# A change to a kernel

A Trainium2 kernel in raw Bass. Each change is traced through the code before it is run; then its result is given, and at the end why.

## The inputs

The reference program's inputs, by name, type and shape:

~~~text
L0_attn_x: float32 [2, 1024, 256]
L0_attn_wq: float32 [256, 256]
L0_attn_wk: float32 [256, 256]
L0_attn_wv: float32 [256, 256]
L0_attn_wo: float32 [256, 256]
L0_attn_fq1_w: float32 [16, 16]
L0_attn_fq1_b: float32 [16]
L0_attn_fq2_w: float32 [16, 16]
L0_attn_fq2_b: float32 [16]
L0_attn_fk1_w: float32 [16, 16]
L0_attn_fk1_b: float32 [16]
L0_attn_fk2_w: float32 [16, 16]
L0_attn_fk2_b: float32 [16]
L0_attn_norm_w: float32 [16]
L0_ffn_ln1_w: float32 [256]
L0_ffn_wq: float32 [256, 2048]
L0_ffn_wk: float32 [256, 512]
L0_ffn_wv: float32 [256, 512]
L0_ffn_wo: float32 [2048, 256]
L0_ffn_ln2_w: float32 [256]
L0_ffn_gate_w: float32 [256, 8]
L0_ffn_w1: float32 [8, 256, 1024]
L0_ffn_w2: float32 [8, 1024, 256]
L0_ffn_w3: float32 [8, 256, 1024]
~~~

## The kernel

This version passes the check below. Parts that the changes do not touch are left out, as marked.

~~~python
from contextlib import ExitStack
import concourse.bass as bass
from concourse import mybir
F32 = mybir.dt.float32
F32R = mybir.dt.float32r
BF16 = mybir.dt.bfloat16
U32 = mybir.dt.uint32
ALU = mybir.AluOpType
ACT = mybir.ActivationFunctionType
AX = mybir.AxisListType
P = 128
D = 256
KB = D // P
BATCH, SEQ = 2, 1024
NT = BATCH * SEQ // P
# ... lines 16 to 18 left out
NH, NKV, DH = 32, 8, 64
G = NH // NKV
E, F = 8, 1024
FB = F // P
TOPK = 2
UR = 3
FIRST = 9
FULL, MIXED = 24, 3
NS = FIRST + FULL + MIXED
UNIT = P // 2
LOADS = FULL + 2 * MIXED
RUN = LOADS // UR
FOUND = FULL + 3 * MIXED
PLAN = ["F"] * 7 + (["M"] + ["F"] * 6) * 2 + ["M"] + ["F"] * 5
AGAIN = 4
SETTLED = NS - AGAIN
# ... lines 35 to 42 left out
ROWS = 4
# ... lines 44 to 46 left out
STEP_ITEM = ["H0", "H1", "H2", "V2", "F0", "F1", "F2", "V1"]
def item_of(t):
    n, ct = divmod(t, TB)
    kind, i = STEP_ITEM[ct]
# ... lines 51 to 70 left out
def expert_slots():
    slots, fulls, load, mixed = [((x,), x % UR * (FIRST // UR) + x // UR) for x in range(FIRST)], [0] * UR, FIRST, 0
    for kind in PLAN:
# ... lines 74 to 82 left out
SLOTS = expert_slots()
UNIT_OF_LOAD = {x - FIRST: 2 * (column - FIRST) + side for loads, column in SLOTS[FIRST:] for side, x in enumerate(loads)}
UNIT_RUNS = sum(i < UR or UNIT_OF_LOAD[i] != UNIT_OF_LOAD[i - UR] + 2 for i in range(LOADS))
ADDED = [0]
# ... lines 87 to 90 left out
def build(nc, a, out):
    ctx = ExitStack()
    with ctx:
        def sb(name, shape, dt=F32):
            return ctx.enter_context(nc.sbuf_tensor(name, shape, dt))
# ... lines 96 to 113 left out
        def S(name):
            if name not in sems:
                sems[name] = ctx.enter_context(nc.semaphore(name))
            return sems[name]
        bank = [ctx.enter_context(nc.psum_tensor(f"bank{i}", [P, 512], F32)) for i in range(4)]
        wide = ctx.enter_context(nc.psum_tensor("wide", [P, 4, 512], F32))
        x_all = sb("x_all", [P, NT, D])
        acc = sb("acc", [P, NT, D])
# ... lines 122 to 194 left out
        vt = sb("vt", [P, 2, TB, DH])
# ... lines 196 to 236 left out
        full = sb("full", [P, 2, E, NT])
# ... lines 238 to 251 left out
        prod = sb("prod", [P, TOPK, BATCH, E, TB])
# ... lines 253 to 258 left out
        slotei = sb("slotei", [1, FIRST + LOADS], mybir.dt.int32)
# ... lines 260 to 262 left out
        freshi = sb("freshi", [1, FIRST + LOADS], mybir.dt.int32)
        hundreds = sb("hundreds", [P, 2, NT])
        unitno = sb("unitno", [1, FIRST + LOADS])
        restart = sb("restart", [P, E, TB])
        C = TOPK * NT
# ... lines 268 to 279 left out
        torow = sb("torow", [P, NS + MIXED], U32)
# ... lines 281 to 285 left out
        tileno = sb("tileno", [P, NT], BF16)
        token1 = sb("token1", [P, 1])
        nowhere = sb("nowhere", [P, 1])
        relu = [spare[:, i * 4 * P:(i + 1) * 4 * P] for i in range(2)]
        gated = spare[:, 8 * P:(8 + FB) * P].rearrange("p (f c) -> p f c", f=FB)
        xs_sb = [spare[:, (16 + KB * u) * P:(16 + KB * (u + 1)) * P] for u in range(UR)]
# ... lines 292 to 297 stand in the diff
            def sb_early(name, shape, dt):
                return early.enter_context(nc.sbuf_tensor(name, shape, dt))
            khi = sb_early("khi", [P, 3 * HALF], F32R)
            klo = sb_early("klo", [P, 3 * HALF], F32R)
            qhl = sb_early("qhl", [P, G, 3 * HALF], F32R)
        gturn = sb("gturn", [P, FB, P])
# ... lines 304 to 308 left out
        wpart = sb("wpart", [P, FOUND])
        shifted = sb("shifted", [P, MIXED])
        wshifted = sb("wshifted", [P, MIXED])
        passed = sb("passed", [1, LOADS, 2 * E])
# ... lines 313 to 318 stand in the diff
        last_rstd = sb("last_rstd", [P, AGAIN])
        y_sb = [sb(f"y_sb{u}", [P, D]) for u in range(UR)]
        first_hT = spare[:, 0:KB * TB * P].rearrange("p (k n) -> p k n", k=KB)
        first_places = wq_g[:].rearrange("p i k n -> p (i k n)").bitcast(BF16).rearrange("p (c x) -> p c x", c=TOPK * TB)
# ... lines 323 to 329 left out
        def _(sp):
            for n, w in enumerate(("wq", "wk", "wv", "wo")):
                sp.dma_start(wnat[:, n], a[f"L0_attn_{w}"].rearrange("(k p) d -> p k d", p=P)).then_inc(S("wnat_loaded"), 16)
            for t, w in ((ln1, "ln1_w"), (ln2, "ln2_w")):
                for k in range(KB):
                    sp.dma_start(t[:, k:k + 1], a[f"L0_ffn_{w}"][k * P:(k + 1) * P].rearrange("(e o) -> e o", o=1)).then_inc(S("ln_loaded"), 16)
            sp.dma_start(gate[:], a["L0_ffn_gate_w"].rearrange("(k p) e -> p k e", p=P)).then_inc(S("ln_loaded"), 16)
# ... lines 337 to 340 left out
            def load_group(g):
                sp.dma_start(wq_g[:, g % 2], wq_v[:, :, g * (G * DH):(g + 1) * (G * DH)]).then_inc(S(f"w_loaded{g % 2}"), 16)
                sp.dma_start(wkv_g[:, g % 2, :, 0:DH], wk_v[:, :, g * DH:(g + 1) * DH]).then_inc(S(f"w_loaded{g % 2}"), 16)
                sp.dma_start(wkv_g[:, g % 2, :, DH:2 * DH], wv_v[:, :, g * DH:(g + 1) * DH]).then_inc(S(f"w_loaded{g % 2}"), 16)
            load_group(0)
            load_group(1)
            sp.wait_ge(S("ao_psum"), TB)
            for u in range(2):
                for g in range(NKV):
# ... lines 350 to 355 stand in the diff
            w1_v = a["L0_ffn_w1"].rearrange("e (k p) f -> p e k f", p=P)
            w3_v = a["L0_ffn_w3"].rearrange("e (k p) f -> p e k f", p=P)
            w2_v = a["L0_ffn_w2"].rearrange("e (f p) d -> p e f d", p=P)
            h_v = hbuf[0:NT * P].rearrange("(t p) d -> p t d", p=P)
            t_v = tbuf.rearrange("(t p) d -> p t d", p=P)
            sp.wait_ge(S("acc_done"), BATCH * NKV * TB - TB)
            sp.dma_start(h_v[:, 0:TB], acc[:, 0:TB]).then_inc(S("h_stored"), 16)
            def store_rows(i):
                sp.wait_ge(S("t_ready"), i + 1)
                rows = rT_all[:, i % 2, i // 2 * SEQ:(i // 2 + 1) * SEQ].rearrange("p (t c) -> p t c", t=4)
                sp.dma_start(t_v[:, i * 4:(i + 1) * 4], rows).then_inc(S("t_stored"), 16)
            def load_w1(u, e, fresh):
                sp.dma_start(w1_e[u], w1_v[:, bass.ds(e, 1)].rearrange("p o k f -> p (o k) f"), cond=fresh != 0).then_inc(S(f"w1_loaded{u}"), 16)
            def load_w3(u, e, fresh):
                sp.dma_start(w3_e[u], w3_v[:, bass.ds(e, 1)].rearrange("p o k f -> p (o k) f"), cond=fresh != 0).then_inc(S(f"w3_loaded{u}"), 16)
            def load_w2(u, e, fresh):
                sp.dma_start(w2_e[u], w2_v[:, bass.ds(e, 1)].rearrange("p o f d -> p (o f) d"), cond=fresh != 0).then_inc(S(f"w2_loaded{u}"), 16)
            store_rows(0)
            store_rows(1)
            sp.wait_ge(S("slots_known"), 1)
            for load in range(FIRST):
                u = load % UR
                slot = u * (FIRST // UR) + load // UR
                e = sp.value_load(slotei[0:1, slot:slot + 1], min_val=0, max_val=E - 1)
                fresh = sp.value_load(freshi[0:1, slot:slot + 1], min_val=0, max_val=1)
                if load == 0:
                    sp.wait_ge(S("pT_psum"), blocks_before(TILES - 1))
                if load == 2:
                    sp.wait_ge(S("o2_psum"), TILES)
                if load >= UR:
                    sp.wait_ge(S(f"load_used{u}"), load // UR)
                load_w1(u, e, fresh)
                if load == 1:
                    sp.wait_ge(S("o2_psum"), TILES - 1)
                load_w3(u, e, fresh)
                if load == 0:
                    sp.wait_ge(S("pT_psum"), blocks_before(TILES))
                load_w2(u, e, fresh)
                if load == 2:
                    sp.wait_ge(S("acc_done"), BATCH * NKV * TB)
                    sp.dma_start(h_v[:, TB:NT], acc[:, TB:NT]).then_inc(S("h_stored"), 16)
                if load == 7:
# ... lines 398 to 404 stand in the diff
                    e = sp.value_load(slotei[0:1, bass.ds(slot, 1)], min_val=0, max_val=E - 1)
                    fresh = sp.value_load(freshi[0:1, bass.ds(slot, 1)], min_val=0, max_val=1)
# ... lines 407 to 415 stand in the diff
        def _(gp):
            nc.gpsimd.memset(ident[:], 0.0).then_inc(S("constants_ready"), 1)
            nc.gpsimd.memset(tri[:], 1.0).then_inc(S("constants_ready"), 1)
# ... lines 419 to 423 left out
            nc.gpsimd.iota(hundreds[:, 0], [[P, NT]], base=0, channel_multiplier=0,
                           allow_small_or_imprecise_dtypes=True).then_inc(S("constants_ready"), 1)
            nc.gpsimd.iota(hundreds[:, 1], [[P, NT]], base=UNIT, channel_multiplier=0,
# ... lines 427 to 431 left out
            nc.gpsimd.iota(tileno[:], [[1, NT]], base=0, channel_multiplier=0,
                           allow_small_or_imprecise_dtypes=True).then_inc(S("constants_ready"), 1)
            nc.gpsimd.iota(token1[:], [[0, 1]], base=1, channel_multiplier=1,
                           allow_small_or_imprecise_dtypes=True).then_inc(S("constants_ready"), 1)
            nc.gpsimd.iota(nowhere[:], [[0, 1]], base=NT * P + 1, channel_multiplier=1,
                           allow_small_or_imprecise_dtypes=True).then_inc(S("constants_ready"), 1)
# ... lines 438 to 443 stand in the diff
                                    pattern=[[-1, P]], channel_multiplier=1).then_inc(S("constants_ready"), 1)
            nc.gpsimd.affine_select(out=tri[:], in_=tri[:], compare_op=ALU.is_ge, fill=0.0, base=0,
                                    pattern=[[1, P]], channel_multiplier=-1).then_inc(S("constants_ready"), 1)
# ... lines 447 to 450 left out
            nc.gpsimd.memset(starts[:, FIRST:FIRST + LOADS:RUN], 1.0).then_inc(S("constants_ready"), 1)
            gp.wait_ge(S("constants_ready"), 23)
            nc.gpsimd.affine_select(out=headmask[:], in_=headmask[:], compare_op=ALU.is_ge, fill=0.0, base=DK - 1,
                                    pattern=[[DK, HB]], channel_multiplier=-1).then_inc(S("constants_ready"), 1)
            nc.gpsimd.tensor_copy(rep[:], ident[0:DK, 0:DK].rearrange("p (o e) -> p o e", o=1).to_broadcast([DK, HB, DK])).then_inc(S("constants_ready"), 1)
            nc.gpsimd.memset(vp[:], 0.0).then_inc(S("constants_ready"), 1)
            nc.gpsimd.memset(state[:], 0.0).then_inc(S("constants_ready"), 1)
            gp.wait_ge(S("constants_ready"), NCONST - 3)
            nc.gpsimd.tensor_scalar(bd[:], headmask[:].rearrange("p (h o) -> p h o", o=1).to_broadcast([P, HB, DK]), 1.0 / DK, None, ALU.mult).then_inc(S("constants_ready"), 1)
            nc.gpsimd.tensor_tensor(rowpairs[:], headmask[:, 0:2 * HR], headmask[:, 2 * HR:4 * HR], ALU.add).then_inc(S("constants_ready"), 1)
            gp.wait_ge(S("constants_ready"), NCONST - 1)
# ... lines 462 to 464 left out
            for u in range(UR):
                at = 0
                while at < RUN:
                    first = UNIT_OF_LOAD[at * UR + u]
                    run = 1
                    while at + run < RUN and UNIT_OF_LOAD[(at + run) * UR + u] == first + 2 * run:
                        run += 1
                    nc.gpsimd.iota(unitno[:, FIRST + u * RUN + at:FIRST + u * RUN + at + run], [[2, run]], base=first, channel_multiplier=0,
                                   allow_small_or_imprecise_dtypes=True).then_inc(S("constants_ready"), 1)
                    at += run
            def power(i, n, dst, src, asked, given):
                gp.wait_ge(S(asked), i + 1)
                nc.gpsimd.tensor_tensor(dst, src, neghalf[:].to_broadcast([P, n]), ALU.pow).then_inc(S(given), 1)
            def x_power(part):
                gp.wait_ge(S("ve_x"), part + 1)
                dst = x_part(hrstd, part)
                nc.gpsimd.tensor_tensor(dst, x_part(hve, part), neghalf[:].rearrange("p (o t) -> p o t", o=1).to_broadcast(dst.shape), ALU.pow).then_inc(S("rstd_x"), 1)
            x_power(0)
            def pair_step(s):
                front, mid, back = s < TB, 1 <= s <= TB, 2 <= s <= TB + 1
                if back:
                    power(s - 2, BATCH, rstds["ao"], ves["ao"], "ve_ao", "rstd_ao")
                    gp.wait_ge(S("aon_ready"), s - 1)
                    xb = x_pairs(x_all, s - 2)
                    nc.gpsimd.tensor_tensor(xb, xb, aon, ALU.add).then_inc(S("x1_ready"), 1)
                if mid and s < TB:
                    gp.wait_ge(S("o_psum"), s)
                    gp.wait_ge(S("kvt_ready"), s)
                    nc.gpsimd.tensor_tensor(state, state, kvt, ALU.add).then_inc(S("state_ready"), 1)
                if front:
                    gp.wait_ge(S("qT_ready"), s + 1)
                    if s:
                        gp.wait_ge(S("scores1"), 2 * s - 1)
                    nc.gpsimd.tensor_tensor(qx[:, 0].rearrange("p b h c -> p h b c"), qT[:, 0].rearrange("p (o b) c -> p o b c", o=1).to_broadcast([P, HR, BATCH, P]),
                                            rowmask[:].rearrange("p (h o q) -> p h o q", o=1, q=1).to_broadcast([P, HR, BATCH, P]), ALU.mult).then_inc(S("qx0_ready"), 1)
# ... lines 500 to 504 left out
            def double(n, half):
                i = n * 2 + half
                cols = slice(place_in_half(n, half), place_in_half(n, half) + HALF)
                gp.wait_ge(S("khi_ready"), i + 1)
                if i:
                    gp.wait_ge(S("k_doubled"), i)
                nc.gpsimd.tensor_copy(khi[DH:P, cols], khi[0:DH, cols]).then_inc(S("khi_doubled"), 1)
                gp.wait_ge(S("khi_doubled"), i + 1)
                gp.wait_ge(S("klo_ready"), i + 1)
                nc.gpsimd.tensor_copy(klo[DH:P, cols], klo[0:DH, cols]).then_inc(S("k_doubled"), 1)
            for s in range(TB + 2):
                pair_step(s)
                if s == TB - 1:
                    gp.wait_ge(S("v_psum"), TB)
                    nc.gpsimd.memset(causal, 0.0).then_inc(S("causal_ready"), 1)
                    gp.wait_ge(S("causal_ready"), 1)
                    nc.gpsimd.affine_select(out=causal[:, SEQ - P:SEQ], in_=causal[:, SEQ - P:SEQ], compare_op=ALU.is_ge, fill=MASKED, base=0,
                                            pattern=[[-1, P]], channel_multiplier=1).then_inc(S("causal_ready"), 1)
                if s == TB:
                    gp.wait_ge(S("rstd_y"), TB - 1)
                    double(0, 0)
                    gp.wait_ge(S("k_doubled"), 1)
# ... lines 527 to 530 left out
            gp.wait_ge(S("k_doubled"), 2 * NSEQ)
            power(0, TB, hrstd[:, 0:TB], hve[:, 0:TB], "ve_h", "rstd_h")
            def gather(e):
                u, slot = e % UR, SLOTS[e][1]
# ... lines 535 to 546 stand in the diff
                gather(e)
            gp.wait_ge(S("rows_ready"), 2)
            gp.wait_ge(S("h_stored"), 32)
            for e in range(NS):
                u = e % UR
                parts, slot = SLOTS[e]
                if e == 2:
                    power(1, TB, hrstd[:, TB:NT], hve[:, TB:NT], "ve_h", "rstd_h")
                if e + UR == FIRST:
                    gp.wait_ge(S("t_stored"), 16 * 4)
                    gp.wait_ge(S("rows_ready"), 3)
                if e + UR < NS:
                    gp.wait_ge(S("sT_psum"), e + 1)
                    gather(e + UR)
                if e == FIRST:
                    gp.wait_ge(S("rows_ready"), 4)
# ... lines 563 to 583 stand in the diff
                    if e:
                        gp.wait_ge(S("added"), ADDED[e] + 16 * side)
                    nc.gpsimd.indirect_dma_start(out=hbuf, out_offset=bass.IndirectOffsetOnAxis(ap=torow[:, column:column + 1], axis=0),
                                                 in_=y_sb[u][:], in_offset=None, compute_op=ALU.add).then_inc(S("added"), 16)
            gp.wait_ge(S("stored"), 16 * (NT // 2))
            for i in range(AGAIN):
                column = SLOTS[SETTLED + i][1]
                gp.wait_ge(S("final_ready"), i + 1)
                if i:
                    gp.wait_ge(S("final_stored"), 16 * i)
                nc.gpsimd.indirect_dma_start(out=out.rearrange("b s d -> (b s) d"), out_offset=bass.IndirectOffsetOnAxis(ap=torow[:, column:column + 1], axis=0),
                                             in_=hrow[i][:], in_offset=None, bounds_check=NT * P - 1, oob_is_err=False, compute_op=ALU.bypass).then_inc(S("final_stored"), 16)
            gp.wait_ge(S("final_stored"), 16 * AGAIN)
        @block.scalar
        def _(act):
            x_tiles = x_all[:].rearrange("p (b t) d -> p b t d", b=BATCH)
# ... lines 600 to 620 left out
            def evacuate_features():
                for n in range(4):
                    act.wait_ge(S("wfeat_psum"), n + 1)
                    nc.scalar.copy(wfeat[:, n], wide[:, n, :].rearrange("p (k d) -> p k d", k=KB)).then_inc(S("wfeat_ready"), 1)
            def whole(x):
                return x.rearrange("p k b c -> p (k b c)")
            def normal_x(s):
# ... lines 628 to 630 left out
                xt, nmrs, stds = x_pairs(x_all, s), x_pairs_of(xnmr, s), x_pairs_of(hrstd, s)
# ... lines 632 to 634 left out
            def pair_step(s):
# ... lines 636 to 691 left out
                if back:
                    tile = x_pairs(acc, s - 2)
                    act.wait_ge(S("y_ready"), s - 1)
# ... lines 695 to 741 left out
            def evacuate_rows(i):
                act.wait_ge(S("hT_psum"), i + 1)
                nc.scalar.copy(hT_part(2 * i, 2), bank_of(f"rows{i}").rearrange("p (k c) -> p k c", k=KB)).then_inc(S("hT0_ready"), 1)
# ... lines 745 to 796 left out
            def root(q):
                cols = slice(4 * q, 4 * q + 4)
                act.wait_ge(S("mean_f"), q + 1)
                nc.scalar.activation(hve[:, cols], hmean[:, cols, 1], ACT.Sqrt, bias=eps[:, 0:1]).then_inc(S("std_f"), 1)
            def root_of(i):
                act.wait_ge(S("mean_f"), 4 + i + 1)
                nc.scalar.activation(last_std[:, i:i + 1], last_mean[:, i, 1:2], ACT.Sqrt, bias=eps[:, 0:1]).then_inc(S("std_f"), 1)
            def normal_h(q):
                act.wait_ge(S("nmr_ready"), q + 1)
                for i in range(4 * q, 4 * q + 4):
                    ins = nc.scalar.activation(acc[:, i], acc[:, i], ACT.Identity, scale=hrstd[:, i:i + 1], bias=nmr[:, i:i + 1])
                    if i % 2:
                        ins.then_inc(S("fn_ready"), 1)
            evacuate_slot(0, 1)
            for e in range(NS):
                u = e % UR
                parts, slot = SLOTS[e]
                for half in range(2):
                    act.wait_ge(S("up_psum"), e * 2 + half + 1)
# ... lines 816 to 845 stand in the diff
                if e == 0 or e == FIRST:
                    act.wait_ge(S("weights_known"), 1 if e == 0 else 2)
                if e >= UR:
                    act.wait_ge(S("added"), ADDED[e - UR + 1])
                nc.scalar.activation(y_sb[u][:], bank[u][:, 0:D], ACT.Copy, scale=wrow[:, slot:slot + 1]).then_inc(S(f"y_ready{u}"), 1)
# ... lines 851 to 855 left out
                        scale_row(TB + (e - 3) * 4 + i)
                if e == 4:
                    exponent_of_second(1)
# ... lines 859 to 864 stand in the diff
        def _(v):
            def tiles_of(part):
                return [i for i in range(NT) if (i % TB > 0) == part]
            def x_statistics(part, tiles, loaded):
                v.wait_ge(S(loaded), 16 * BATCH)
                for i in tiles:
                    ins = nc.vector.bn_stats(stf[:, i], x_all[:, i])
# ... lines 872 to 889 left out
            for n in range(4):
                ins = nc.vector.tensor_tensor(fdiagT[:, n], bank[0][:, n * DK:(n + 1) * DK].rearrange("p (o e) -> p o e", o=1).to_broadcast([P, HB, DK]),
                                              headmask[:].rearrange("p (h o) -> p h o", o=1).to_broadcast([P, HB, DK]), ALU.mult)
# ... lines 893 to 907 left out
            def mask(s, half):
                k, jj = half // 2, half % 2
                v.wait_ge(S("scores1"), 2 * s + k + 1)
                nc.vector.tensor_tensor(sm[:, k, 2 * jj:2 * jj + 2].rearrange("p j b h c -> p (j b h) c"),
                                        wide[:, 2 * jj:2 * jj + 2].rearrange("p a (h c) -> p (a h) c", c=P),
                                        tri[:].rearrange("p (o c) -> p o c", o=1).to_broadcast([P, HB, P]), ALU.mult).then_inc(S("sm_ready"), 1)
            def pair_step(s):
# ... lines 915 to 962 left out
                if back:
# ... lines 964 to 966 left out
                    ins.then_inc(S("y_ready"), 1)
# ... lines 968 to 974 left out
                if back:
                    v.wait_ge(S("yss_ready"), i)
                    nc.vector.tensor_scalar(ves["y"], ysum[:], 1.0 / D, EPS, ALU.mult, ALU.add).then_inc(S("ve_y"), 1)
# ... lines 978 to 990 left out
            def low_part(item):
# ... lines 992 to 998 left out
                elif i == 0:
                    v.wait_ge(S("khi_ready"), n * 2 + half + 1)
                    v.wait_ge(S("vT_ready"), n * 2 + half + 1)
                    nc.vector.tensor_tensor(klo[0:DH, at:at + HALF], src[0:DH], khi[0:DH, at:at + HALF].bitcast(F32), ALU.subtract).then_inc(S("klo_ready"), 1)
# ... lines 1003 to 1027 left out
            def step(ins):
                steps[0] += 1
                ins.then_inc(S("router_steps"), 1)
                v.wait_ge(S("router_steps"), steps[0])
            def over_tiles(x):
                return x.rearrange("p (e o) -> p e o", o=1).to_broadcast([P, E, TB])
            def over_all(x):
                return x.rearrange("p (b e o) -> p b e o", b=1, o=1).to_broadcast([P, BATCH, E, TB])
            def over_slots(x, n):
                return x.rearrange("p (c o) -> p c o", o=1).to_broadcast([P, x.shape[1], n])
            def tiles_in(s):
                return slice(s * TB, (s + 1) * TB)
            def take_rows(i):
                v.wait_ge(S("hT_psum"), i + 1)
                nc.vector.tensor_copy(hT_part(2 * i, 2), bank_of(f"rows{i}").rearrange("p (k c) -> p k c", k=KB)).then_inc(S("hT1_ready"), 1)
# ... lines 1043 to 1045 left out
            def mean_square(s):
                v.wait_ge(S("hss_ready"), s + 1)
                nc.vector.tensor_scalar(hve[:, tiles_in(s)], hss[:, tiles_in(s)], 1.0 / D, EPS, ALU.mult, ALU.add).then_inc(S("ve_h"), 1)
# ... lines 1049 to 1056 left out
            def pick_two(s):
                step(nc.vector.tensor_copy(topf[:, tiles_in(s)], topi[:, tiles_in(s), 0:TOPK]))
                for k in range(TOPK):
                    ins = nc.vector.tensor_tensor(pick[:, k, s], over_tiles(experts[:]),
                                                  topf[:, tiles_in(s), k].rearrange("p (o t) -> p o t", o=1).to_broadcast([P, E, TB]), ALU.is_equal)
# ... lines 1062 to 1069 left out
            def rank_all(s):
                step(nc.vector.tensor_tensor(rank[:, s], upto[:, s], ranked[:, 1], ALU.subtract))
                step(nc.vector.tensor_tensor(rank[:, s], rank[:, s], ranked[:, 0], ALU.add))
            def spread_of(s):
                v.wait_ge(S("rstd_h"), s + 1)
                step(nc.vector.tensor_tensor(spread[:, s], top[:, tiles_in(s), 1], top[:, tiles_in(s), 0], ALU.subtract))
                nc.vector.tensor_tensor(spread[:, s], spread[:, s], hrstd[:, tiles_in(s)], ALU.mult).then_inc(S("spread_ready"), 1)
            def shares_of(s):
# ... lines 1078 to 1081 left out
                cs = slice(s * TOPK * TB, (s + 1) * TOPK * TB)
                whole_share = shares[:, s].rearrange("p k t -> p (k t)")
                step(nc.vector.tensor_copy(wsplit[:, 0, cs], whole_share))
                step(nc.vector.tensor_tensor(wrest[:, 0, cs], whole_share, wsplit[:, 0, cs], ALU.subtract))
                step(nc.vector.tensor_copy(wsplit[:, 1, cs], wrest[:, 0, cs]))
                step(nc.vector.tensor_tensor(wrest[:, 1, cs], wrest[:, 0, cs], wsplit[:, 1, cs], ALU.subtract))
                step(nc.vector.tensor_copy(wsplit[:, 2, cs], wrest[:, 1, cs]))
            def rows_of(batches):
                n = len(batches)
                bs = slice(batches[0], batches[-1] + 1)
                for k in range(TOPK):
                    ins = nc.vector.tensor_tensor(prod[:, k, bs], pick[:, k, bs], place[:, bs], ALU.mult)
                step(ins)
                for b in batches:
                    for k in range(TOPK):
                        ins = nc.vector.tensor_reduce(row[:, b, k], prod[:, k, b].rearrange("p e t -> p t e"), AX.X, ALU.add)
                step(ins)
                step(nc.vector.tensor_scalar(row[:, bs], row[:, bs], -1.0, None, ALU.add))
            def split_rows(batches):
                cs = slice(batches[0] * TOPK * TB, (batches[-1] + 1) * TOPK * TB)
                bs = slice(batches[0], batches[-1] + 1)
                step(nc.vector.tensor_copy(rowi[:, bs], row[:, bs]))
                rows = rowi[:, bs].rearrange("p b k t -> p (b k t)")
                nc.vector.tensor_scalar(sloti[:, cs], rows, 7, None, ALU.logical_shift_right)
                step(nc.vector.tensor_scalar(posi[:, cs], rows, P - 1, None, ALU.bitwise_and))
                nc.vector.tensor_copy(posf[:, cs], posi[:, cs])
                step(nc.vector.tensor_copy(slotf[:, cs], sloti[:, cs]))
            def mark_places(i, dst):
                cs = slice(i * TB, (i + 1) * TB)
                nc.vector.tensor_tensor(dst, places[:].rearrange("p (o c) -> p o c", o=1).to_broadcast([P, TB, P]),
                                        over_slots(posf[:, cs], P), ALU.is_equal).then_inc(S("inplace_ready"), 1)
            def mark_slots(slots, values, batches, n):
                cs = slice(0, (batches[-1] + 1) * TOPK * TB)
                count = (batches[-1] + 1) * TOPK * TB
                step(nc.vector.tensor_tensor(slots[:], slotnob[:, 0:n].rearrange("p (o s) -> p o s", o=1).to_broadcast([P, count, n]), over_slots(slotf[:, cs], n), ALU.is_equal))
                nc.vector.tensor_scalar(values[:, :, 1], slots[:], token1[:, 0:1], None, ALU.mult)
                for b in batches:
                    for k in range(TOPK):
                        cs = slice((b * TOPK + k) * TB, (b * TOPK + k + 1) * TB)
# ... lines 1121 to 1126 left out
            def name_slots(ls):
# ... lines 1128 to 1130 left out
                nc.vector.tensor_copy(freshi[:, ls], loads[:, ls])
                nc.vector.tensor_copy(slotei[:, ls], slotm[:, ls]).then_inc(S("slots_known"), 1)
# ... lines 1133 to 1198 left out
            def second_router(e):
# ... lines 1200 to 1276 left out
                if e == 6:
# ... lines 1278 to 1288 left out
                    for rows, columns in ((upper, both), (lower, elsewhere)):
                        nc.vector.tensor_scalar(torow[rows, columns], ones[rows, 0:MIXED], nowhere[rows, 0:1], -1.0, ALU.mult, ALU.add)
                    for rows, columns, source in ((slice(0, P), mine, mine), (lower, both, both), (upper, elsewhere, both)):
                        ins = nc.vector.scalar_tensor_tensor(out=torow[rows, columns], in0=tok1[rows, source], scalar=-1.0, in1=away[rows, source], op0=ALU.add, op1=ALU.add)
# ... lines 1293 to 1297 left out
                if e == 8:
# ... lines 1299 to 1303 left out
                    nc.vector.tensor_copy(wrow[:, mine], wpart[:, 0:FULL])
# ... lines 1305 to 1307 left out
            for t in range(TILES + 2):
# ... lines 1309 to 1325 left out
                if weighing:
                    n, ct = divmod(t - 2, TB)
                    v.wait_ge(S("proj2"), t - 1)
                    at = acc[:, n % BATCH * TB + ct]
                    nc.vector.tensor_tensor(at, bank[2][:, 2 * P:2 * P + D], at, ALU.add).then_inc(S("acc_done"), 1)
# ... lines 1331 to 1333 left out
            def statistics(q):
                tiles = range(4 * q, 4 * q + 4)
                v.wait_ge(S(f"h_loaded{q}"), 16)
                for i in tiles:
                    ins = nc.vector.bn_stats(stf[:, i], acc[:, i])
                step(ins)
                for i in tiles:
                    ins = nc.vector.bn_aggr(hmean[:, i], stf[:, i])
                ins.then_inc(S("mean_f"), 1)
            def scale_of(q):
                cols = slice(4 * q, 4 * q + 4)
                v.wait_ge(S("std_f"), q + 1)
# ... lines 1346 to 1360 stand in the diff
                nc.vector.bn_aggr(last_mean[:, i], last_st[:, i]).then_inc(S("mean_f"), 1)
# ... lines 1362 to 1369 stand in the diff
                for half in range(2):
                    v.wait_ge(S("relu_ready"), e * 2 + half + 1)
# ... lines 1372 to 1402 stand in the diff
        @block.tensor
        def _(pe):
            mm = nc.tensor.matmul
            pe.wait_ge(S("constants_ready"), NCONST)
            pe.wait_ge(S("wnat_loaded"), 64)
            for w, to in ((2, bank[1]), (3, bank[2])):
                for k in range(KB):
                    for f in range(KB):
                        ins = nc.tensor.transpose(to[:, (k * KB + f) * P:(k * KB + f + 1) * P], wnat[:, w, f, k * P:(k + 1) * P], ident[:])
# ... lines 1412 to 1414 left out
            def turn(to, src, given):
                for k in range(KB):
                    for b in range(BATCH):
                        ins = nc.tensor.transpose(to[:, (k * BATCH + b) * P:(k * BATCH + b + 1) * P], src(k, b), ident[:])
# ... lines 1419 to 1425 left out
            for n in range(4):
                if n == 2:
                    turn_xn(0)
                for k in range(KB):
                    for f in range(KB):
                        ins = mm(wide[:, n, (k * KB + f) * P:(k * KB + f + 1) * P], wnat[:, n // 2, f, k * P:(k + 1) * P],
# ... lines 1432 to 1435 left out
            def pair_step(s, front, mid, last):
                def feature(to, n, given):
                    if s == 0:
                        pe.wait_ge(S("wfeat_ready"), n + 1)
                    for f in range(KB):
                        for k in range(KB):
                            ins = mm(to[:, f * BATCH * P:(f + 1) * BATCH * P], wfeat[:, n, k, f * P:(f + 1) * P],
                                     xnT[:, k].rearrange("p b c -> p (b c)"), start=(k == 0), stop=(k == KB - 1))
                    ins.then_inc(S(given), 1)
                def linear_score(k):
# ... lines 1446 to 1448 left out
                    for b in range(BATCH):
                        for j in range(ROWS):
                            rows = slice(j * P // ROWS, (j + 1) * P // ROWS)
                            ins = mm(wide[:, j, b * HR * P:(b + 1) * HR * P], kT[rows, k, b], qx[rows, k, b].rearrange("p h c -> p (h c)"), start=True, stop=True)
# ... lines 1453 to 1556 left out
            def project(item):
                n, i, half = item
                wait_bank(item)
                to = bank_of(item)
# ... lines 1561 to 1618 left out
            def turn_part(t, p):
                for m in third(t, p):
                    wait_bank((t, m))
                    to = bank_of((t, m))
# ... lines 1623 to 1639 left out
            def ranks_of(s, to):
                flat = picked[:, s].rearrange("p e t -> p (e t)")
                mm(to[:, 0:E * TB], tri[:], flat, start=True, stop=True)
                mm(to[:, E * TB:2 * E * TB], ones[:], flat, start=True, stop=True).then_inc(S("ranks_psum"), 1)
# ... lines 1644 to 1651 left out
            def route(what):
                wait_bank(what)
                to = bank_of(what)
# ... lines 1655 to 1720 left out
            def route_second(e):
# ... lines 1722 to 1727 left out
                if e < 2:
                    for x in range(2):
                        to = bank[(e + 1 + x) % UR]
# ... lines 1731 to 1749 left out
                if e == 8:
                    pe.wait_ge(S("router_steps"), reached["worth_shares1"])
                    pe.wait_ge(S("y_ready0"), 3)
                    find(1, free, worth, slice(2, 5), FOUND)
# ... lines 1754 to 1759 left out
            def full_slot(e, load):
                u, w = e % UR, load % UR
                for half in range(2):
                    for at, weights, loaded, name in ((0, w1_e[w], "w1_loaded", "up_psum"), (2, w3_e[w], "w3_loaded", "gate_psum")):
                        if half == 0:
                            pe.wait_ge(S(f"{loaded}{w}"), 16 * (load // UR + 1))
                        for f in range(4):
                            for k in range(KB):
                                ins = mm(wide[:, at + half, f * P:(f + 1) * P], weights[:, k, (half * 4 + f) * P:(half * 4 + f + 1) * P], sT[u][:, k],
# ... lines 1769 to 1772 left out
                if e >= UR:
                    pe.wait_ge(S(f"y_ready{u}"), e // UR)
                for f in range(FB):
                    if f % 4 == 0:
                        pe.wait_ge(S("gated_ready"), e * 2 + f // 4 + 1)
                    ins = mm(bank[u][:, 0:D], gated[:, f], w2_e[w][:, f], start=(f == 0), stop=(f == FB - 1))
                ins.then_inc(S(f"load_used{w}"), 1)
            def mixed_slot(e, loads, turned):
                u = e % UR
                def both(at, half, weights, name):
                    for k in range(KB):
                        for side, load in enumerate(loads):
                            rows = slice(side * UNIT, (side + 1) * UNIT)
                            ins = mm(wide[rows, at + half, :], sT[u][:, k, rows], weights[load % UR][:, k, half * 4 * P:(half + 1) * 4 * P],
                                     start=(k == 0), stop=(k == KB - 1))
                    ins.then_inc(S(name), 1)
                def turn_gated(half):
                    pe.wait_ge(S("gated_ready"), e * 2 + half + 1)
                    for f in range(4):
                        ins = nc.tensor.transpose(wide[:, half, f * P:(f + 1) * P], gated_tok[:, (half * 4 + f) * P:(half * 4 + f + 1) * P], ident[:])
                    ins.then_inc(S("gturn_psum"), 1)
                def down(half):
                    pe.wait_ge(S("gturn_ready"), turned + half + 1)
                    for f in range(half * 4, half * 4 + 4):
                        for side, load in enumerate(loads):
                            rows = slice(side * UNIT, (side + 1) * UNIT)
                            ins = mm(bank[u][rows, 0:D], gturn[:, f, rows], w2_e[load % UR][:, f], start=(f == 0), stop=(f == FB - 1))
                            if f == FB - 1:
                                ins.then_inc(S(f"load_used{load % UR}"), 1)
# ... lines 1802 to 1804 left out
                for load in loads:
                    pe.wait_ge(S(f"w3_loaded{load % UR}"), 16 * (load // UR + 1))
                both(2, 0, w3_e, "gate_psum")
                both(0, 1, w1_e, "up_psum")
# ... lines 1809 to 1819 stand in the diff
                pe.wait_ge(S("sT_ready"), e + 1)
                if e:
                    pe.wait_ge(S("gated_ready"), e * 2)
                if len(loads) == 1:
                    full_slot(e, loads[0])
                else:
                    mixed_slot(e, loads, 2 * (column - FIRST - FULL))
# ... lines 1827 to 1829 left out
def kernel(**inputs):
# ... lines 1831 to 1835 left out
    for name in _INS:
        x = _np.ascontiguousarray(inputs[name])
        arrays[f"in_{name}"] = x
        aps[name] = nc.dram_tensor(f"in_{name}", x.shape, mybir.dt.from_np(x.dtype), kind="ExternalInput").ap()
    out = nc.dram_tensor("out_0", (BATCH, SEQ, D), F32, kind="ExternalOutput").ap()
# ... lines 1841 to 1843 left out
~~~

## The check

Each version is built for the chip and then run in the instruction-level simulator with its race detector on. The run must end, and the outputs must be finite and agree with the reference within bounds. A version can fail by a data race, a semaphore race, a deadlock, NaN or inf, wrong values, a read of memory that it has not written, or a refusal by the build. The simulator fills memory that was never written with NaN and refuses most reads of bytes that still belong to an earlier tile.

## Change 1, to the kernel above

~~~diff
--- before.py
+++ after.py
@@ -292,6 +292,7 @@
         sT = [spare[:, (24 + KB * u) * P:(24 + KB * (u + 1)) * P].rearrange("p (k c) -> p k c", k=KB) for u in range(UR)]
         gated_tok = spare[:, 8 * P:(8 + FB) * P]
         tbuf = nc.dram_tensor("tbuf", (NT * P, D), F32, kind="Internal").ap()
+        ybuf = nc.dram_tensor("ybuf", (NT * P + P, D), F32, kind="Internal").ap()
         xbuf = nc.dram_tensor("xbuf", (NT * P, D), F32, kind="Internal").ap()
         hbuf = nc.dram_tensor("hbuf", (NT * P + P, D), F32, kind="Internal").ap()
         with ExitStack() as early:
@@ -313,6 +314,7 @@
         nmr = sb("nmr", [P, NT])
         hrow = [sb(f"hrow{i}", [P, D]) for i in range(AGAIN)]
         xrow = [sb(f"xrow{i}", [P, D]) for i in range(AGAIN)]
+        yrow = [vt[:].rearrange("p a b c -> p (a b c)")[:, i * D:(i + 1) * D] for i in range(AGAIN)]
         last_st = sb("last_st", [P, AGAIN, 6])
         last_mean = sb("last_mean", [P, AGAIN, 2])
         last_std = sb("last_std", [P, AGAIN])
@@ -350,6 +352,9 @@
                     sp.dma_start(wo2[u * DH:(u + 1) * DH, g], wo_v[u][:, g]).then_inc(S("wo2_loaded"), 16)
             sp.wait_ge(S("x1_ready"), TB)
             sp.dma_start(xbuf.rearrange("(t p) d -> p t d", p=P), x_all[:]).then_inc(S("x_stored"), 16)
+            sp.wait_ge(S("y_cleared"), 1)
+            for i in range(NT + 1):
+                sp.dma_start(ybuf[i * P:(i + 1) * P], xrow[0][:]).then_inc(S("y_cleared"), 16)
             for g in range(2, NKV):
                 sp.wait_ge(S("projected"), 6 * BATCH * (g - 1))
                 load_group(g)
@@ -398,7 +403,15 @@
                     store_rows(2)
                     store_rows(3)
             sp.wait_ge(S("slots_known"), 2)
-            with sp.Fori(0, RUN) as it:
+            def load_last(u):
+                slot = FIRST + u * RUN + RUN - 1
+                sp.wait_ge(S(f"load_used{u}"), RUN - 1 + FIRST // UR)
+                e = sp.value_load(slotei[0:1, slot:slot + 1], min_val=0, max_val=E - 1)
+                fresh = sp.value_load(freshi[0:1, slot:slot + 1], min_val=0, max_val=1)
+                load_w1(u, e, fresh)
+                load_w3(u, e, fresh)
+                load_w2(u, e, fresh)
+            with sp.Fori(0, RUN - 1) as it:
                 for u in range(UR):
                     sp.wait_ge(S(f"load_used{u}"), it + FIRST // UR)
                     slot = it + (FIRST + u * RUN)
@@ -407,9 +420,16 @@
                     load_w1(u, e, fresh)
                     load_w3(u, e, fresh)
                     load_w2(u, e, fresh)
+            for u in range(UR - 1):
+                load_last(u)
+            sp.wait_ge(S("added"), ADDED[SETTLED])
+            for q in range(4):
+                tiles = slice(q * (NT // 4), (q + 1) * (NT // 4))
+                sp.dma_start(acc[:, tiles], h_v[:, tiles]).then_inc(S(f"h_loaded{q}"), 16)
+            load_last(UR - 1)
             out_v = out.rearrange("b (t p) d -> p (b t) d", p=P)
             for q in range(NT // 2):
-                sp.wait_ge(S("out_ready"), q + 1)
+                sp.wait_ge(S("fn_low" if q % 2 == 0 else "fn_high"), q // 2 + 1)
                 sp.dma_start(out_v[:, 2 * q:2 * q + 2], x_all[:, 2 * q:2 * q + 2]).then_inc(S("stored"), 16)
             sp.wait_ge(S("stored"), 16 * (NT // 2))
         @block.gpsimd
@@ -438,6 +458,7 @@
             nc.gpsimd.memset(ones[:], 1.0).then_inc(S("constants_ready"), 1)
             nc.gpsimd.memset(restart[:], 1.0).then_inc(S("constants_ready"), 1)
             nc.gpsimd.memset(change[:], 0.0).then_inc(S("constants_ready"), 1)
+            nc.gpsimd.memset(xrow[0][:], 0.0).then_inc(S("y_cleared"), 1)
             nc.gpsimd.memset(starts[:], 0.0).then_inc(S("constants_ready"), 1)
             gp.wait_ge(S("constants_ready"), 17)
             nc.gpsimd.affine_select(out=ident[:], in_=ident[:], compare_op=ALU.not_equal, fill=1.0, base=0,
@@ -535,12 +556,12 @@
                 nc.gpsimd.indirect_dma_start(out=xs_sb[u], out_offset=None, in_=tbuf[0:TB * P] if e < FIRST else tbuf,
                                              in_offset=bass.IndirectOffsetOnAxis(ap=fromrow[:, slot:slot + 1], axis=0)).then_inc(S(f"xs_loaded{u}"), 16)
             def gather_rows(to, rows, column, name):
-                nc.gpsimd.indirect_dma_start(out=to[:], out_offset=None, in_=rows,
+                nc.gpsimd.indirect_dma_start(out=to, out_offset=None, in_=rows,
                                              in_offset=bass.IndirectOffsetOnAxis(ap=fromrow[:, column:column + 1], axis=0)).then_inc(S(name), 16)
             def finish(q):
-                for i in (2 * q, 2 * q + 1):
-                    gp.wait_ge(S("fn_ready"), i + 1)
-                    nc.gpsimd.tensor_tensor(x_all[:, 2 * i:2 * i + 2], x_all[:, 2 * i:2 * i + 2], acc[:, 2 * i:2 * i + 2], ALU.add).then_inc(S("out_ready"), 1)
+                gp.wait_ge(S("fn_ready"), 2 * q + 1)
+                tiles = slice(4 * q, 4 * q + 2)
+                nc.gpsimd.tensor_tensor(x_all[:, tiles], x_all[:, tiles], acc[:, tiles], ALU.add).then_inc(S("fn_low"), 1)
             gp.wait_ge(S("t_stored"), 16 * 2)
             gp.wait_ge(S("rows_ready"), 1)
             for e in range(UR):
@@ -563,21 +584,28 @@
                 if e == SETTLED - 4:
                     gp.wait_ge(S("x_stored"), 16)
                     for i in range(AGAIN):
-                        gather_rows(xrow[i], xbuf, SLOTS[SETTLED + i][1], "x_rows")
-                if e >= SETTLED:
-                    gp.wait_ge(S("added"), ADDED[e])
-                    gather_rows(hrow[e - SETTLED], hbuf[0:NT * P], slot, "h_rows")
+                        gather_rows(xrow[i][:], xbuf, SLOTS[SETTLED + i][1], "kept_rows")
                 if e == SETTLED:
-                    for q in range(4):
-                        gp.wait_ge(S(f"h_loaded{q}"), 16)
-                if e == SETTLED + 2:
-                    finish(0)
+                    gp.wait_ge(S("added"), ADDED[SETTLED])
+                    for i in range(AGAIN):
+                        gather_rows(hrow[i][:], hbuf[0:NT * P], SLOTS[SETTLED + i][1], "kept_rows")
+                    gp.wait_ge(S("y_cleared"), 1 + 16 * (NT + 1))
                 if e == NS - 1:
-                    for q in range(1, 4):
-                        finish(q)
+                    gather_rows(yrow[AGAIN - 1], ybuf[0:NT * P], slot, "extra_rows")
                     continue
                 if e >= SETTLED:
-                    gp.wait_ge(S("h_rows"), 16 * (e - SETTLED + 1))
+                    i = e - SETTLED
+                    gp.wait_ge(S(f"y_ready{u}"), e // UR + 1)
+                    if i:
+                        gp.wait_ge(S("extra_rows"), 16 * i)
+                    nc.gpsimd.indirect_dma_start(out=ybuf, out_offset=bass.IndirectOffsetOnAxis(ap=torow[:, slot:slot + 1], axis=0),
+                                                 in_=y_sb[u][:], in_offset=None, compute_op=ALU.add).then_inc(S("extra_added"), 16)
+                    gp.wait_ge(S("extra_added"), 16 * (i + 1))
+                    gather_rows(yrow[i], ybuf[0:NT * P], slot, "extra_rows")
+                    if e == SETTLED + 1:
+                        for q in range(4):
+                            finish(q)
+                    continue
                 gp.wait_ge(S(f"y_ready{u}"), e // UR + 1)
                 for side in range(len(parts)):
                     column = slot + MIXED if side else slot
@@ -816,30 +844,20 @@
                     if e:
                         act.wait_ge(S("gated_ready"), e * 2)
                     nc.scalar.activation(relu[half], wide[:, half, :], ACT.Relu).then_inc(S("relu_ready"), 1)
-                    if (e, half) == (SETTLED + 1, 0):
+                    if (e, half) == (SETTLED + 1, 1):
                         root(0)
                     if (e, half) == (SETTLED + 2, 0):
-                        normal_h(0)
+                        normal_h(1)
                     if (e, half) == (SETTLED + 2, 1):
-                        root(2)
-                        normal_h(1)
+                        root(3)
+                        normal_h(2)
                     if (e, half) == (SETTLED + 3, 0):
-                        root_of(0)
-                        normal_h(2)
-                    if (e, half) == (SETTLED + 3, 1):
-                        normal_h(3)
                         root_of(1)
                 if e + 1 < NS:
                     evacuate_slot((u + 1) % UR, e + 2)
-                if e == SETTLED:
-                    act.wait_ge(S("added"), ADDED[SETTLED])
-                    for q in range(4):
-                        tiles = slice(4 * q, 4 * q + 4)
-                        act.dma_start(acc[:, tiles], hbuf[0:NT * P].rearrange("(t p) d -> p t d", p=P)[:, tiles]).then_inc(S(f"h_loaded{q}"), 16)
-                if e == SETTLED + 1:
-                    root(1)
                 if e == SETTLED + 2:
-                    root(3)
+                    root_of(0)
+                    normal_h(3)
                 if e == NS - 1:
                     continue
                 act.wait_ge(S(f"load_used{parts[-1] % UR}"), parts[-1] // UR + 1)
@@ -859,6 +877,10 @@
                 if e == SETTLED - 1:
                     nc.scalar.activation(gsum[:, 0:1], eps[:], ACT.Sqrt).then_inc(S("table_loaded"), 1)
                     act.wait_ge(S("table_loaded"), 3)
+                if e == SETTLED + 1:
+                    root(1)
+                    normal_h(0)
+                    root(2)
             root_of(2)
             root_of(3)
         @block.vector
@@ -1346,15 +1368,19 @@
                 step(nc.vector.reciprocal(hrstd[:, cols], hve[:, cols]))
                 nc.vector.scalar_tensor_tensor(out=nmr[:, cols], in0=hmean[:, cols, 0], scalar=-1.0, in1=hrstd[:, cols],
                                                op0=ALU.mult, op1=ALU.mult).then_inc(S("nmr_ready"), 1)
+            def finish_high(q):
+                v.wait_ge(S("fn_ready"), 2 * q + 2)
+                tiles = slice(4 * q + 2, 4 * q + 4)
+                nc.vector.tensor_tensor(x_all[:, tiles], x_all[:, tiles], acc[:, tiles], ALU.add).then_inc(S("fn_high"), 1)
             def complete(i):
                 e = SETTLED + i
                 (load,), slot = SLOTS[e]
                 u = e % UR
-                v.wait_ge(S("h_rows"), 16 * (i + 1))
-                if i < AGAIN - 1:
-                    v.wait_ge(S(f"y_ready{u}"), e // UR + 1)
-                    step(nc.vector.tensor_tensor(hrow[i][:], hrow[i][:], y_sb[u][:], ALU.add))
-                else:
+                if i == 0:
+                    v.wait_ge(S("kept_rows"), 16 * 2 * AGAIN)
+                v.wait_ge(S("extra_rows"), 16 * (i + 1))
+                step(nc.vector.tensor_tensor(hrow[i][:], hrow[i][:], yrow[i], ALU.add))
+                if i == AGAIN - 1:
                     v.wait_ge(S(f"load_used{load % UR}"), load // UR + 1)
                     step(nc.vector.scalar_tensor_tensor(out=hrow[i][:], in0=bank[u][:, 0:D], scalar=wrow[:, slot:slot + 1], in1=hrow[i][:], op0=ALU.mult, op1=ALU.add))
                 step(nc.vector.bn_stats(last_st[:, i], hrow[i][:]))
@@ -1362,8 +1388,8 @@
             def settle(i):
                 v.wait_ge(S("std_f"), 4 + i + 1)
                 step(nc.vector.reciprocal(last_rstd[:, i:i + 1], last_std[:, i:i + 1]))
-                step(nc.vector.tensor_scalar(hrow[i][:], hrow[i][:], last_mean[:, i, 0:1], last_rstd[:, i:i + 1], ALU.subtract, ALU.mult))
-                v.wait_ge(S("x_rows"), 16 * AGAIN)
+                step(nc.vector.scalar_tensor_tensor(out=hrow[i][:], in0=hrow[i][:], scalar=last_mean[:, i, 0:1], in1=last_rstd[:, i:i + 1].to_broadcast([P, D]),
+                                                    op0=ALU.subtract, op1=ALU.mult))
                 nc.vector.tensor_tensor(hrow[i][:], hrow[i][:], xrow[i][:], ALU.add).then_inc(S("final_ready"), 1)
             for e in range(NS):
                 mixed = len(SLOTS[e][0]) == 2
@@ -1372,31 +1398,33 @@
                     v.wait_ge(S("gate_psum"), e * 2 + half + 1)
                     nc.vector.tensor_tensor(gated_tok[:, half * 4 * P:(half + 1) * 4 * P], wide[:, 2 + half, :], relu[half],
                                             ALU.mult).then_inc(S("gated_ready"), 1)
-                    if mixed:
-                        turned = 2 * (SLOTS[e][1] - FIRST - FULL) + half + 1
-                        v.wait_ge(S("gturn_psum"), turned)
-                        nc.vector.tensor_copy(gturn[:, half * 4:half * 4 + 4].rearrange("p f c -> p (f c)"), wide[:, half, :]).then_inc(S("gturn_ready"), 1)
+                for half in range(2 if mixed else 0):
+                    v.wait_ge(S("gturn_psum"), 2 * (SLOTS[e][1] - FIRST - FULL) + half + 1)
+                    nc.vector.tensor_copy(gturn[:, half * 4:half * 4 + 4].rearrange("p f c -> p (f c)"), wide[:, half, :]).then_inc(S("gturn_ready"), 1)
                     if half == 0 and e == SETTLED + 1:
-                        statistics(1)
+                        statistics(0)
                     if half == 0 and e == SETTLED + 2:
-                        scale_of(1)
+                        scale_of(2)
                         statistics(3)
+                        complete(0)
                     if half == 0 and e == SETTLED + 3:
-                        complete(1)
-                        settle(0)
+                        finish_high(1)
+                        finish_high(2)
+                        settle(1)
                 second_router(e)
-                if e == SETTLED:
-                    statistics(0)
                 if e == SETTLED + 1:
                     scale_of(0)
+                    statistics(1)
                     statistics(2)
+                    scale_of(1)
                 if e == SETTLED + 2:
-                    scale_of(2)
                     scale_of(3)
-                    complete(0)
+                    finish_high(0)
+                    complete(1)
+                    settle(0)
                 if e == SETTLED + 3:
+                    finish_high(3)
                     complete(2)
-                    settle(1)
                     settle(2)
                     complete(3)
                     settle(3)
@@ -1809,11 +1837,11 @@
                 both(2, 1, w3_e, "gate_psum")
                 turn_gated(0)
                 turn_next(e)
+                turn_gated(1)
                 for load in loads:
                     pe.wait_ge(S(f"w2_loaded{load % UR}"), 16 * (load // UR + 1))
                 pe.wait_ge(S(f"y_ready{u}"), e // UR)
                 down(0)
-                turn_gated(1)
                 down(1)
             for e in range(NS):
                 loads, column = SLOTS[e]
~~~

### Trace

1. The hunks, in diff order.
   - DRAM `ybuf` [2176, 256] is new. `yrow` is four views over `vt`.
   - SP: 17 DMAs copy `xrow[0]` into `ybuf` on `y_cleared`. The load loop is cut to RUN-1 with `load_last`, the four `h_loaded` DMAs move here from ACT, and stores wait on `fn_low`/`fn_high`.
   - GpSimd: memset of `xrow[0]`; `finish` halves its tiles; `kept_rows`, `extra_added` and `extra_rows` replace the `h_rows` chain for slots 32..35.
   - ACT: `root`, `normal_h` and `root_of` calls move.
   - Vector: `finish_high` is new, `complete` and `settle` change, the mixed `gturn` copy becomes a second `for half` loop, and the calls of `statistics`, `scale_of`, `complete` and `settle` move.
   - PE: `turn_gated(1)` moves ahead of `down(0)`.

2. Constants: NS = 36, LOADS = 30, RUN = 10, SETTLED = 32. PLAN has F at 0..6, M at 7, F at 8..13, M at 14, F at 15..20, M at 21, F at 22..26. With FIRST = 9 the mixed slots are e = 16, 23 and 30. Slots 32..35 (PLAN 23..26) are full, which `(load,), slot = SLOTS[e]` in `complete` also requires.

3. Views and sizes. `vt` is [P, 2, TB, DH] with TB = 8 (NT = 16 over 2 batches), so 2*8*64 = 1024 fp32, exactly 4*D for four `yrow` views. No SBUF is added. The clear covers 17*128 = 2176 rows, equal to NT*P + P. The row count closes. The last readers of `vt` are in left-out lines.

4. The zero source. GpSimd runs `memset(xrow[0][:], 0.0).then_inc(S("y_cleared"), 1)`; SP waits for 1 and issues 17 DMAs of +16 each, total 273. The wait for 1 can be met only by the memset, as the DMAs come after it. GpSimd's wait for `1 + 16 * (NT + 1)` = 273 stands at e == 32, before the first accumulation into `ybuf`. So `ybuf` is zeroed before use.

5. Is `xrow[0]` free when it is gathered into? At e == SETTLED - 4 = 28, GpSimd waits `x_stored` 16 and then gathers into `xrow[0]`. The 17 DMAs reading `xrow[0]` are issued after the `x_stored` DMA, and their full count is awaited only at e = 32. Later SP loads on the same queue finish before e = 28, but the Trainium skill's DMA page says completion is not FIFO per issuing engine. By printed waits, the read and the overwrite are not ordered by the clears' own count. In practice the clears are issued before `load_group(2)`, very far ahead. This is a possible race, dependent on how the detector treats one queue; it is kept for ranking.

6. SP loads. The Fori covers it = 0..8 with waits it + 3. `load_last(u)` waits 9 + 3 = 12 and reads slot 9 + 10u + 9, the index that it = 9 would have given. Loads 36 and 37 (u = 0, 1) precede the wait `added >= ADDED[32]`; load 38 follows it. ADDED[32] needs slots through 31 only. Slot 31 uses load: 9 first slots, full 9..15 take 9..15, the three mixed take two each, so slot 31 takes load 34 and slots 32..35 take 35..38. Load 38 belongs to slot 35 and nothing up to slot 31 needs it, so there is no cycle.

7. PE and mixed slots, e = 16. PE runs `turn_gated(0)` (waits `gated_ready` 33), then `turn_gated(1)` (waits 34), then `down(0)` and `down(1)` wait for `gturn_ready`. Vector now produces both gated halves and then copies both turns. `wide[:, 1]` is overwritten only after gated half 1, which waited for the relu read of that half. Both copies are reached. This order closes, for e = 23 and 30 as well.

8. The Vector loop structure. The old text had one `for half in range(2):` with `if mixed:` in it, followed, at the same body indentation, by `if half == 0 and e == SETTLED + 1:` and its fellows. The new text puts `for half in range(2 if mixed else 0):` at the outer loop's indentation, and the context line `if half == 0 and e == SETTLED + 1:` stands below the `tensor_copy` at the body's indentation. Which loop owns it? The second one.

9. Trips by hand. For e = 30, mixed is true, the range is 0..1, and no condition on SETTLED matches. For e = 33, mixed is false and the range is 0, so `statistics(0)` is never traced. For e = 34, `scale_of(2)`, `statistics(3)` and `complete(0)` vanish; for e = 35, `finish_high(1)`, `finish_high(2)` and `settle(1)` vanish. The former `if e == SETTLED: statistics(0)` is removed too, so no call of `statistics(0)` remains in the printed loop.

10. What follows at e = 33 on Vector? After `second_router(33)` the first call is `scale_of(0)`: `v.wait_ge(S("std_f"), q + 1)`, that is `std_f >= 1`. `std_f` is incremented only by ACT in `root` and `root_of`. ACT's first such call is `root(0)` at (33, 1): `act.wait_ge(S("mean_f"), q + 1)`, that is `mean_f >= 1`. `mean_f` is incremented only by Vector's `statistics` and `complete`. Before `scale_of(0)` none has been issued, and `statistics(1)` and `statistics(2)` come after it in the same stream.

11. Could ACT pass otherwise? The wait in `root(0)` needs 1 with `mean_f` = 0. `root_of` calls come later in its stream and want 5 or more. So Vector waits on ACT and ACT waits on Vector, whatever the timing. GpSimd then stalls in `finish(0)` on `fn_ready` 1, and SP on `fn_low` 1.

12. Remaining places, briefly. `y_sb[2]` of slot 32 is not overwritten, since slot 35 does `continue` on ACT. The `ybuf` accumulations are chained by `extra_added` and `extra_rows` with full counts. The new `settle` operands are SBUF with a [P, 1] scalar and a broadcast second input, which the Vector engine takes.

13. Weighing. The Vector and ACT cycle at slot 33 is certain on every schedule. The reuse of `xrow[0]` at slot 28 is reached earlier, but counts only if the detector gives no order to DMAs of one queue whose successors have been awaited. The forecast is a hang in the tail, with the race as the chief alternative.

Verdict before the run: it deadlocks (chance of passing: 3 in 100).

### Result

The version failed with a data race.

~~~text
RaceCondition: Single-core race (core 0)
WRITE(qhl) without proper synchronization with prior op READ(xrow0) that updates y_cleared to 273, but this WRITE only waited on y_cleared >= 0. The prior op is SDMA packets on HWDGE queue of SP (qSPDynamicHW) engines 0,1,2,3,4,5,6,7,8,9,10,11,12,13,14,15 (#48 on engine 0).
Prior Instruction I-103 :  SP DMACopy out=[dt.float32@ybuf_set+524288:[[256, 128], [1, 256]]] in=[dt.float32@xrow0_set:[[256, 128], [1, 256]]] queue=qSPDynamicHW mode=Copy oob_is_err=True cce_op=AluOpType.bypass single_packet=False ant_dge_precooked=True  update:S[y_cleared]+=16
Current Instruction I-1904 : ACT Activation wait:S[projected]>=6 out=[dt.float32r@qhl_set+4096:[[6144, 64], [1, 512]]] in=[dt.float32@bank3_set:[[512, 64], [1, 512]], 0, 0.125, 0] func=ActivationFunctionType.Copy 
~~~

## Trying a fix

Prior I-103 is the seventeenth clear: offset 524288 is row 2048, and it brings `y_cleared` to 273. Current I-1904 is ACT's `qhl` write, waiting only for `projected` 6. `qhl` comes from `early`, closed before `xrow` is allocated, so both share bytes; the new early `memset(xrow[0][:])` and clears borrow a buffer still occupied by attention. The zero source needs a later lifetime. GpSimd at e = 4 has `sT_psum` 5, behind slot 2's weights and thus `o2_psum` TILES. Clearing after the first nine loads leaves slot 4 reachable; awaiting 273 at e = 28 protects the gather. Elsewhere, steps 8 to 11's loop is mended, and the fourth `extra_rows` gather waits for 48, since its increments could fill `complete(2)`'s wait.

~~~diff
--- before.py
+++ after.py
@@ -353,7 +353,4 @@
             sp.wait_ge(S("x1_ready"), TB)
             sp.dma_start(xbuf.rearrange("(t p) d -> p t d", p=P), x_all[:]).then_inc(S("x_stored"), 16)
-            sp.wait_ge(S("y_cleared"), 1)
-            for i in range(NT + 1):
-                sp.dma_start(ybuf[i * P:(i + 1) * P], xrow[0][:]).then_inc(S("y_cleared"), 16)
             for g in range(2, NKV):
                 sp.wait_ge(S("projected"), 6 * BATCH * (g - 1))
@@ -403,4 +400,7 @@
                     store_rows(2)
                     store_rows(3)
+            sp.wait_ge(S("y_cleared"), 1)
+            for i in range(NT + 1):
+                sp.dma_start(ybuf[i * P:(i + 1) * P], xrow[0][:]).then_inc(S("y_cleared"), 16)
             sp.wait_ge(S("slots_known"), 2)
             def load_last(u):
@@ -459,5 +459,4 @@
             nc.gpsimd.memset(restart[:], 1.0).then_inc(S("constants_ready"), 1)
             nc.gpsimd.memset(change[:], 0.0).then_inc(S("constants_ready"), 1)
-            nc.gpsimd.memset(xrow[0][:], 0.0).then_inc(S("y_cleared"), 1)
             nc.gpsimd.memset(starts[:], 0.0).then_inc(S("constants_ready"), 1)
             gp.wait_ge(S("constants_ready"), 17)
@@ -580,8 +579,11 @@
                     gp.wait_ge(S("sT_psum"), e + 1)
                     gather(e + UR)
+                if e == 4:
+                    nc.gpsimd.memset(xrow[0][:], 0.0).then_inc(S("y_cleared"), 1)
                 if e == FIRST:
                     gp.wait_ge(S("rows_ready"), 4)
                 if e == SETTLED - 4:
                     gp.wait_ge(S("x_stored"), 16)
+                    gp.wait_ge(S("y_cleared"), 1 + 16 * (NT + 1))
                     for i in range(AGAIN):
                         gather_rows(xrow[i][:], xbuf, SLOTS[SETTLED + i][1], "kept_rows")
@@ -590,6 +592,6 @@
                     for i in range(AGAIN):
                         gather_rows(hrow[i][:], hbuf[0:NT * P], SLOTS[SETTLED + i][1], "kept_rows")
-                    gp.wait_ge(S("y_cleared"), 1 + 16 * (NT + 1))
                 if e == NS - 1:
+                    gp.wait_ge(S("extra_rows"), 16 * (AGAIN - 1))
                     gather_rows(yrow[AGAIN - 1], ybuf[0:NT * P], slot, "extra_rows")
                     continue
@@ -1399,7 +1401,4 @@
                     nc.vector.tensor_tensor(gated_tok[:, half * 4 * P:(half + 1) * 4 * P], wide[:, 2 + half, :], relu[half],
                                             ALU.mult).then_inc(S("gated_ready"), 1)
-                for half in range(2 if mixed else 0):
-                    v.wait_ge(S("gturn_psum"), 2 * (SLOTS[e][1] - FIRST - FULL) + half + 1)
-                    nc.vector.tensor_copy(gturn[:, half * 4:half * 4 + 4].rearrange("p f c -> p (f c)"), wide[:, half, :]).then_inc(S("gturn_ready"), 1)
                     if half == 0 and e == SETTLED + 1:
                         statistics(0)
@@ -1412,4 +1411,7 @@
                         finish_high(2)
                         settle(1)
+                for half in range(2 if mixed else 0):
+                    v.wait_ge(S("gturn_psum"), 2 * (SLOTS[e][1] - FIRST - FULL) + half + 1)
+                    nc.vector.tensor_copy(gturn[:, half * 4:half * 4 + 4].rearrange("p f c -> p (f c)"), wide[:, half, :]).then_inc(S("gturn_ready"), 1)
                 second_router(e)
                 if e == SETTLED + 1:
~~~

The memset and clears now follow attention and precede the reuse of `xrow[0]`; no memory is added and the total stays 273. SP's new wait needs only slots reached with the nine first loads. With the half calls back in the two-trip loop, `mean_f`, `std_f` and `nmr_ready` advance in matching order. Remaining risks are left-out readers of `vt`, or another race in the rearranged tail. These weigh moderately against a pass. Chance of passing: 77 in 100.

The patched version passed the check.

The pass confirms that the patched version runs clean as a whole; it was not run on a chip. The later memset and clears cure the `qhl` fault, giving up their overlap with attention. No hunk was tested alone, so neither the moved `gturn` loop nor the wait for 48 is proven by itself. That `sT_psum` 5 lies behind slot 2's weights rests partly on left-out lines of `turn_next` and `full_slot`, and that `o2_psum` TILES follows the last use of `khi`, `klo` and `qhl` rests on left-out lines too; the try did not say so.

## Why change 1 failed

The deciding rule is that a use of a buffer over a closed scope's bytes must be ordered against that scope's uses of the same bytes wherever one of the two is a write; it comes from the code and the message. Before the change `xrow[0]` was first written at slot 28, long after attention, and that late start protected it.

A chip can be harmed (not run). The message shows that ACT's write waited for none of the clears (`y_cleared >= 0`), and the DMA page of the Trainium skill makes the full semaphore count the proof that a DMA has finished. The last chunk fills only rows past NT*P, which are never gathered, but the earlier clears read the same bytes, so non-zero values can enter gathered `ybuf` rows.

The trace in hindsight. Step 5 asked "Is `xrow[0]` free when it is gathered into?" and looked only at the late gather. No step asked who owns those bytes when `memset(xrow[0][:], 0.0)` and the 17 reads run. Step 4 concluded "So `ybuf` is zeroed before use", assuming that the zeros stay in place. `double(0, 0)` at s == TB shows attention starting before the last `x1_ready`.

Steps 8 to 11 found a separate Vector and ACT cycle that the code supports (not run). It lies in the tail, after the race; the patched version puts the half == 0 calls back in the two-trip loop, and its run ended. Step 11 misplaces GpSimd's stall: at slot 33 it waits for `y_ready0` to reach 12 before `finish(0)`, and ACT, held in `root(0)`, never gives that increment. The overlap at slot 28 that step 5 held possible is closed by the wait for the full clear count before that gather.

Step 12's "chained ... with full counts" is true of the accumulations but passes over the last gather: slot 35 had no wait on `extra_rows`, so Vector's wait for 48 could be met partly by its increments. The patched version adds that wait.

To carry over. When a change uses a buffer earlier than before, check whether it was allocated after a closed scope, and order its new writes against that scope's reads and writes of the same bytes, and its new reads against that scope's writes there.
